# A change to a kernel

A Trainium2 kernel in raw Bass. Each change is traced through the code before it is run; then its result is given, and at the end why.

## The kernel

This version passes the check below.

~~~python
from contextlib import ExitStack
import concourse.bass as bass
from concourse import mybir
ALU = mybir.AluOpType
ACT = mybir.ActivationFunctionType
AX_X = mybir.AxisListType.X
F32 = mybir.dt.float32
F32R = mybir.dt.float32r
P = 128
LN_EPS = 1e-5
RMS_EPS = 1e-6
NSTACK = 3
LAG = 13
PV_LAG = LAG + 2
C_LAG = PV_LAG + 16
A_FROM = 9
A_PER_X = 4
M_FROM = 56
M_EVERY = 1
T_FROM = 80
T_EVERY = 2
NEARLY = 3
WARM = 12
NSPLIT = 3
NRAW = 3
def bank_uses(pairs):
    place = {}
    for banks, uses in pairs:
        for n, use in enumerate(uses):
            place[use] = (banks[n % len(banks)], n // len(banks))
    return place
def flamingo_block(nc, x_tiles, ctx_T, attn_w, ffn_w, expert_w, out, NB, L):
    D = x_tiles.shape[2]
    DC, _, LK = ctx_T.shape
    NEXP, _, EW = expert_w.shape
    NE = NEXP - 1
    FF = EW // 3
    NT = NB * L // P
    TB = L // P
    KC = LK // P
    DH = 8
    NH = D // DH
    NG = NH // 2
    NQ = NH // 4
    SCALE_X = float(D) ** -0.5
    SCALE_H = float(DH) ** -0.5
    NHEADS = NB * NH
    HALF = NB * L // 2
    scratch = nc.dram_tensor("split_scratch", [NB, 2, 2, 2, DH, NG, L], F32, kind="Internal").ap()
    SLOTS_X = NT + 5
    misc_at = {}
    for b in range(NB):
        misc_at.setdefault(16 * b + 9, []).append(("mT0", b))
        misc_at.setdefault(16 * b + 17, []).append(("mT1", b))
        steps = [(0, "uT"), (2, "cT"), (4, "wo"), (5, "square"), (7, "h2"), (8, "h2T"), (10, "router")]
        if b % 2:
            steps += [(11, "route_exp1"), (12, "route_top"), (14, "route_exp2"), (15, "route_weights")]
        for off, step in steps:
            misc_at.setdefault(16 * b + C_LAG + off, []).append((step, b))
    SLOTS_A = max(misc_at) + 1
    items = ([(e, 0) for e in range(NEARLY)] + [(e, h) for e in range(NEARLY, NEXP) for h in range(2)]
             + [(e, 1) for e in range(NEARLY)])
    NI = len(items)
    load_of = [0]
    for n in range(1, NI):
        load_of.append(load_of[-1] + (items[n][0] != items[n - 1][0]))
    NLOAD = load_of[-1] + 1
    expert_of = {load: e for load, (e, h) in zip(load_of, items)}
    last_item_of = {load: n for n, load in enumerate(load_of)}
    thirds = [(n, k) for n in range(NI) for k in range(3)] + [(NI, 2)]
    order = [("x", i) for i in range(A_FROM)]
    a = 0
    for i in range(A_FROM, SLOTS_X):
        order += [("x", i)] + [("a", a + j) for j in range(A_PER_X)]
        a += A_PER_X
    early = 0
    for i in range(a, SLOTS_A):
        order.append(("a", i))
        due = M_FROM <= i < T_FROM and (i - M_FROM) % M_EVERY == 0 or i >= T_FROM and (i - T_FROM) % T_EVERY == 0
        if due and early < 3 * NEARLY:
            order.append(("m", early))
            early += 1
    NTANH = -(-early // 3)
    order += [("m", i) for i in range(early, len(thirds))]
    def use_before(n, b):
        return order.index(("m", 3 * (n + 1) + 2)) < order.index(("a", 16 * b + C_LAG + 4))
    pair_uses = {"turn": [("xnT", 0)], "proj": [("k", 0), ("v", 0), ("q", 0)], "sum": [], "misc": []}
    for stage, i in order:
        if stage == "x":
            if i < NT:
                pair_uses["sum"].append(("s", i))
            if 0 <= i - 2 < NT:
                pair_uses["misc"].append(("o", i - 2))
            b = i // 2 + 1
            if i < NT and b < NB:
                if i % 2 == 0:
                    pair_uses["proj"] += [("k", b), ("v", b)]
                else:
                    pair_uses["turn"].append(("xnT", b))
                    pair_uses["proj"].append(("q", b))
            if 0 <= i - 1 < NT:
                pair_uses["turn"].append(("pT", i - 1))
            if i >= 5 and i % 2 == 1 and (i - 5) // 2 < NB:
                pair_uses["turn"].append(("hT", (i - 5) // 2))
            if i >= 6 and i % 2 == 0 and (i - 6) // 2 < NB:
                pair_uses["proj"] += [("qk2", (i - 6) // 2), ("v2", (i - 6) // 2)]
        if stage == "a":
            if i < NHEADS:
                pair_uses["turn"].append(("max", i))
            if 0 <= i - LAG < NHEADS:
                pair_uses["proj"].append(("exp", i - LAG))
            if 0 <= i - PV_LAG < NHEADS and (i - PV_LAG) % 4 == 0:
                pair_uses["sum"].append(("pv", (i - PV_LAG) // 4))
            for step, b in misc_at.get(i, []):
                if step == "uT":
                    pair_uses["misc"] += [("uT", b, 0), ("uT", b, 1)]
                elif step in ("mT0", "mT1"):
                    pair_uses["misc"].append(("mT", b, int(step[2])))
                elif step in ("cT", "wo", "h2T", "router"):
                    pair_uses["misc"].append((step, b))
        if stage == "m":
            n, k = thirds[i]
            if k < 2:
                pair_uses["turn"].append(("gate", n, k))
                pair_uses["proj"].append(("up", n, k))
            elif n >= 1:
                pair_uses["sum"].append(("down", n - 1))
    place = bank_uses([((0, 1), pair_uses["turn"]), ((2, 3), pair_uses["proj"]),
                       ((4, 5), pair_uses["sum"]), ((6, 7), pair_uses["misc"])])
    with ExitStack() as ctx:
        def sb(name, shape, dt=F32):
            return ctx.enter_context(nc.sbuf_tensor(name, shape, dt))
        def sem(name):
            return ctx.enter_context(nc.semaphore(name))
        banks = [ctx.enter_context(nc.psum_tensor(f"bank{i}", [P, 512], F32)) for i in range(8)]
        filled = [sem(f"filled{i}") for i in range(8)]
        emptied = [sem(f"emptied{i}") for i in range(8)]
        ident = sb("ident", [P, P])
        tg = sb("tg", [P, 2])
        warm = sb("warm", [P, 512], F32R)
        attn_s = sb("attn_s", [P, 4 * D + 4])
        Wk_s, Wv_s, Wq_s, bv_row = (attn_s[:, i * D:(i + 1) * D] for i in range(4))
        bk_s, bq_s = attn_s[:, 4 * D:4 * D + 1], attn_s[:, 4 * D + 1:4 * D + 2]
        gates = attn_s[:, 4 * D + 2:4 * D + 4]
        ffn_s = sb("ffn_s", [P, 4 * D + NE + 2])
        wqk = ffn_s[:, 0:2 * D].rearrange("k (i m) -> k i m", i=2)
        wv_s, wo_s = ffn_s[:, 2 * D:3 * D], ffn_s[:, 3 * D:4 * D]
        router_s = ffn_s[:, 4 * D:4 * D + NE]
        n1_s, n2_s = ffn_s[:, 4 * D + NE:4 * D + NE + 1], ffn_s[:, 4 * D + NE + 1:4 * D + NE + 2]
        router_pad = sb("router_pad", [D, P])
        xs = sb("xs", [P, NT, D])
        x1 = sb("x1", [P, NT, D])
        y = sb("y", [P, NT, D])
        ctxT = sb("ctxT", [DC, NB, LK])
        kT = sb("kT", [D, NB, LK])
        vx = sb("vx", [P, NB * KC, D])
        qT = sb("qT", [D, NB, L])
        xnT = sb("xnT", [D, NB, L])
        probs = sb("probs", [P, 2, LK])
        probsT = sb("probsT", [P, 2, KC, P])
        bn6 = sb("bn6", [P, 2, NT, 6])
        mv = sb("mv", [P, 2, NT, 2])
        small = sb("small", [P, 12, NT])
        neg_half = sb("neg_half", [P, 2, TB])
        ms2 = sb("ms2", [P, NT])
        split = sb("split", [P, 2, 2, 2, L], F32R)
        vh = sb("vh", [P, NT, NH, 32])
        q_st = sb("q_st", [P, NSTACK, NG, L], F32R)
        k_st = sb("k_st", [P, NSTACK, NH, L], F32R)
        mxs = sb("mxs", [P, NB, TB, NH])
        negmT = sb("negmT", [NH // 2, 2, L], F32R)
        ep = sb("ep", [P, 3, TB, L])
        u = probsT[:].rearrange("p n c t -> p (n c t)").rearrange("p (g s) -> p g s", g=NQ)
        rden = sb("rden", [P, TB, NH])
        cn = sb("cn", [P, TB, NH, DH])
        cT = sb("cT", [D, L])
        h2 = sb("h2", [P, TB, D])
        h2T = probs[:].rearrange("p n s -> p (n s)").rearrange("p (b s) -> p b s", b=NB)
        h2hi, h2lo = sb("h2hi", [D, NB * L], F32R), sb("h2lo", [D, NB * L], F32R)
        rt = sb("rt", [P, 12, NT, NE])
        rs = sb("rs", [P, 12, NT])
        widx = sb("widx", [P, NE])
        cw = sb("cw", [P, NT, NE])
        raw = sb("raw", [P, NRAW, 3, FF])
        whi, wlo = sb("whi", [D, NSPLIT, 2, FF], F32R), sb("wlo", [D, NSPLIT, 2, FF], F32R)
        silu = kT[:].rearrange("p b t -> p (b t)").rearrange("p (n f t) -> p n f t", n=2, f=2)
        act_t = vx[:].rearrange("p a d -> p (a d)").rearrange("p (n f t) -> p n f t", n=2, f=2)
        ld_x = [sem(f"ld_x{i}") for i in range(2)]
        ld_ctx = [sem(f"ld_ctx{i}") for i in range(2)]
        ld_attn, ld_ffn = sem("ld_attn"), sem("ld_ffn")
        ld_raw = [sem(f"ld_raw{e}") for e in range(NRAW)]
        pads_copied = sem("pads_copied")
        scratch_written = [sem(f"scratch_written{b}") for b in range(NB)]
        stacked = [sem(f"stacked{b}") for b in range(NB)]
        m_placed = [sem(f"m_placed{i}") for i in range(2 * NB)]
        out_stored = sem("out_stored")
        pool_step, dve_step = sem("pool_step"), sem("dve_step")
        ident_ready, tg_ready, xb_ready = sem("ident_ready"), sem("tg_ready"), sem("xb_ready")
        router_ready, vh_ready, zeros_ready, pick_ready = sem("router_ready"), sem("vh_ready"), sem("zeros_ready"), sem("pick_ready")
        m_rows_zero = sem("m_rows_zero")
        xn_ready, hs_ready, hi_ready = sem("xn_ready"), sem("hs_ready"), sem("hi_ready")
        nb_ready = sem("nb_ready")
        norm1_in, norm1_out, norm2_in, norm2_out, norm3_out = (
            sem("norm1_in"), sem("norm1_out"), sem("norm2_in"), sem("norm2_out"), sem("norm3_out"))
        ms2_ready, h2_ready, h2s_ready, w_split = sem("ms2_ready"), sem("h2_ready"), sem("h2s_ready"), sem("w_split")
        tanh_ready, warm_ready = sem("tanh_ready"), sem("warm_ready")
        pv_heads, route_in, route_exp = sem("pv_heads"), sem("route_in"), sem("route_exp")
        def b_of(use):
            return banks[place[use][0]]
        def may_fill(eng, use):
            bank, before = place[use]
            if before:
                eng.wait_ge(emptied[bank], before)
        def full(use):
            return filled[place[use][0]]
        def is_full(eng, use):
            bank, before = place[use]
            eng.wait_ge(filled[bank], before + 1)
        def free(use):
            return emptied[place[use][0]]
        def is_read(eng, use):
            bank, before = place[use]
            eng.wait_ge(emptied[bank], before + 1)
        def pv_done(eng, n):
            if n % 4 == 3:
                is_full(eng, ("pv", n // 4))
            else:
                eng.wait_ge(pv_heads, 3 * (n // 4) + n % 4 + 1)
        block = ctx.enter_context(nc.Block())
        def load_raw(sp, w):
            sp.dma_start(raw[:, w % NRAW].rearrange("p k f -> p (k f)"),
                         expert_w[expert_of[w]]).then_inc(ld_raw[w % NRAW], 16)
        def stack(sp, b):
            s = b % NSTACK
            is_read(sp, ("qk2", b))
            for qk in range(2):
                for part in range(2):
                    sp.dma_start(scratch[b, qk, :, part].rearrange("p d g s -> p (d g) s"),
                                 split[:, b % 2, part, qk, :].bitcast(F32)).then_inc(scratch_written[b], 16)
            sp.wait_ge(scratch_written[b], 64)
            if b == 0:
                sp.wait_ge(zeros_ready, 1)
                sp.wait_ge(pick_ready, 1)
            elif b >= NSTACK:
                sp.wait_ge(m_rows_zero, b - NSTACK + 1)
            for p in range(2):
                for a in range(2):
                    r = 32 * p + 16 * a
                    q_src = scratch[b, 0, p, a].rearrange("d g s -> d (g s)").unsqueeze(0).broadcast_to([2, DH, NG * L])
                    sp.dma_start(q_st[r:r + 16, s].rearrange("r g s -> r (g s)").bitcast(F32),
                                 q_src).then_inc(stacked[b], 16)
                    k_src = scratch[b, 1, p].rearrange("c d g s -> (c d) g s")
                    sp.dma_start(k_st[r:r + 16, s, p::2, :].bitcast(F32), k_src).then_inc(stacked[b], 16)
        def place_m(sp, b, half):
            is_read(sp, ("mT", b, half))
            is_read(sp, ("max", NH * b + 8 * half + 7))
            i, r = 2 * b + half, 64 + 8 * half
            src = negmT[:, i % 2, :].bitcast(F32).unsqueeze(1).broadcast_to([NH // 2, NG // 2, L])
            sp.dma_start(q_st[r:r + 8, b % NSTACK, 4 * half:4 * half + 4, :].bitcast(F32), src).then_inc(m_placed[i], 16)
        @block.sync
        def _(sp):
            sp.dma_start(ctxT[:, 0:1], ctx_T[:, 0:1]).then_inc(ld_ctx[0], 16)
            sp.dma_start(attn_s[:], attn_w).then_inc(ld_attn, 16)
            sp.dma_start(xs[:, 0:4], x_tiles[:, 0:4]).then_inc(ld_x[0], 16)
            sp.dma_start(xs[:, 4:8], x_tiles[:, 4:8]).then_inc(ld_x[1], 16)
            sp.dma_start(ctxT[:, 1:4], ctx_T[:, 1:4]).then_inc(ld_ctx[1], 16)
            sp.dma_start(ffn_s[:], ffn_w).then_inc(ld_ffn, 16)
            for e in range(NRAW):
                load_raw(sp, e)
            sp.wait_ge(zeros_ready, 1)
            sp.wait_ge(pick_ready, 1)
            k_words, q_words = k_st[:].bitcast(F32), q_st[:].bitcast(F32)
            for s in range(1, NSTACK):
                sp.dma_start(k_words[0:32, s, 1::2], k_words[0:32, 0, 1::2]).then_inc(pads_copied, 16)
                sp.dma_start(k_words[32:64, s, 0::2], k_words[32:64, 0, 0::2]).then_inc(pads_copied, 16)
                sp.dma_start(k_words[64:P, s], k_words[64:P, 0]).then_inc(pads_copied, 16)
                sp.dma_start(q_words[64:P, s], q_words[64:P, 0]).then_inc(pads_copied, 16)
            sp.wait_ge(pads_copied, 64 * (NSTACK - 1))
            stack(sp, 0)
            stack(sp, 1)
            place_m(sp, 0, 0)
            stack(sp, 2)
            place_m(sp, 0, 1)
            place_m(sp, 1, 0)
            stack(sp, 3)
            for i in range(3, 8):
                place_m(sp, i // 2, i % 2)
            for w in range(NRAW, NLOAD):
                is_full(sp, ("down", last_item_of[w - NRAW]))
                load_raw(sp, w)
            for h in range(2):
                is_read(sp, ("down", max(n for n, it in enumerate(items) if it[1] == h)))
                sp.dma_start(out[:, h * 4:h * 4 + 4], x1[:, h * 4:h * 4 + 4]).then_inc(out_stored, 16)
            sp.wait_ge(out_stored, 32)
        @block.gpsimd
        def _(pool):
            done = [0]
            def step(ins):
                done[0] += 1
                ins.then_inc(pool_step, 1)
                pool.wait_ge(pool_step, done[0])
            step(nc.gpsimd.memset(ident[:], 0.0))
            nc.gpsimd.affine_select(out=ident[:], in_=ident[:], compare_op=ALU.not_equal, fill=1.0, base=0,
                                    pattern=[[-1, P]], channel_multiplier=1).then_inc(ident_ready, 1)
            step(nc.gpsimd.memset(neg_half[:], -0.5))
            nc.gpsimd.memset(router_pad[:], 0.0).then_inc(pool_step, 1)
            for i in range(NE):
                last = nc.gpsimd.memset(widx[:, i:i + 1], float(NE - i))
            last.then_inc(pool_step, 1)
            done[0] += 2
            pool.wait_ge(ident_ready, 1)
            k_words = k_st[:, 0].bitcast(F32)
            pool.wait_ge(pool_step, done[0])
            step(nc.gpsimd.memset(k_words[0:32, 1::2], 0.0))
            step(nc.gpsimd.memset(k_words[32:64, 0::2], 0.0))
            nc.gpsimd.memset(q_st[64:P, 0].bitcast(F32), 0.0).then_inc(zeros_ready, 1)
            pool.wait_ge(zeros_ready, 1)
            def norm1(b):
                ts = slice(b * TB, (b + 1) * TB)
                pool.wait_ge(norm1_in, b + 1)
                nc.gpsimd.tensor_tensor(small[:, 8, ts], small[:, 0, ts], neg_half[:, 0], ALU.pow).then_inc(norm1_out, 1)
            def norm2(b):
                ts = slice(b * TB, (b + 1) * TB)
                pool.wait_ge(norm2_in, b + 1)
                nc.gpsimd.tensor_tensor(small[:, 5:7, ts], small[:, 3:5, ts], neg_half[:], ALU.pow).then_inc(norm2_out, 1)
            def norm3(b):
                ts = slice(b * TB, (b + 1) * TB)
                pool.wait_ge(ms2_ready, TB * (b + 1))
                step(nc.gpsimd.tensor_scalar(small[:, 7, ts], ms2[:, ts], RMS_EPS, None, ALU.add))
                nc.gpsimd.tensor_tensor(small[:, 11, ts], small[:, 7, ts], neg_half[:, 0], ALU.pow).then_inc(norm3_out, 1)
            for b in range(NB):
                norm1(b)
            pool.wait_ge(ld_attn, 16)
            pool.wait_ge(tg_ready, 1)
            step(nc.gpsimd.tensor_scalar(bv_row, bv_row, tg[:, 0:1], None, ALU.mult))
            for b in range(NB):
                pool.wait_ge(ld_x[b // 2], 16)
                pool.wait_ge(xn_ready, b + 1)
                xb = xs[:, b * TB:(b + 1) * TB, :]
                nc.gpsimd.tensor_tensor(xb, xb, bv_row.unsqueeze(1).broadcast_to([P, TB, D]),
                                        ALU.add).then_inc(xb_ready, 1)
            pool.wait_ge(ld_ffn, 16)
            pool.wait_ge(pool_step, done[0])
            nc.gpsimd.tensor_copy(router_pad[:, 0:NE], router_s).then_inc(router_ready, 1)
            step(nc.gpsimd.memset(vh[:, 0:4], 0.0))
            step(nc.gpsimd.memset(vh[:, 4:8], 0.0))
            nc.gpsimd.memset(vh[:, :, :, DH:DH + 1], 1.0).then_inc(vh_ready, 1)
            def split_weights(w):
                pool.wait_ge(ld_raw[w % NRAW], 16 * (w // NRAW + 1))
                if w >= NSPLIT:
                    is_full(pool, ("up", last_item_of[w - NSPLIT], 1))
                step(nc.gpsimd.tensor_copy(whi[:, w % NSPLIT], raw[:, w % NRAW, 0:2]))
                nc.gpsimd.tensor_tensor(wlo[:, w % NSPLIT], raw[:, w % NRAW, 0:2], whi[:, w % NSPLIT].bitcast(F32),
                                        ALU.subtract).then_inc(w_split, 1)
            norm2(0)
            split_weights(0)
            norm2(1)
            split_weights(1)
            norm2(2)
            norm2(3)
            split_weights(2)
            def split_h2(b):
                is_read(pool, ("h2T", b))
                step(nc.gpsimd.tensor_copy(h2hi[:, b * L:(b + 1) * L], h2T[:, b, :]))
                nc.gpsimd.tensor_tensor(h2lo[:, b * L:(b + 1) * L], h2T[:, b, :],
                                        h2hi[:, b * L:(b + 1) * L].bitcast(F32), ALU.subtract).then_inc(h2s_ready, 1)
            for b in range(NB - NSTACK):
                is_read(pool, ("exp", NH * (b + 1) - 1))
                pool.wait_ge(w_split, NSPLIT)
                nc.gpsimd.memset(q_st[64:96, b % NSTACK].bitcast(F32), 0.0).then_inc(m_rows_zero, 1)
                pool.wait_ge(m_rows_zero, b + 1)
            ahead = NSPLIT
            for b in range(NB):
                norm3(b)
                split_h2(b)
                while ahead < NLOAD and (b == NB - 1 or use_before(last_item_of[ahead - NSPLIT], b + 1)):
                    split_weights(ahead)
                    ahead += 1
        @block.scalar
        def _(act):
            act.wait_ge(ld_attn, 16)
            nc.scalar.activation(tg[:], gates, ACT.Tanh).then_inc(tg_ready, 1)
            def kv(b):
                is_full(act, ("k", b))
                nc.scalar.activation(kT[:, b, :], b_of(("k", b))[:], ACT.Identity,
                                     bias=bk_s).then_inc(free(("k", b)), 1)
                is_full(act, ("v", b))
                nc.scalar.copy(vx[:, b * KC:(b + 1) * KC, :].rearrange("p c d -> p (c d)"),
                               b_of(("v", b))[:]).then_inc(free(("v", b)), 1)
            act.wait_ge(ident_ready, 1)
            pick = ident[64:P, 64:64 + NH].unsqueeze(2).broadcast_to([64, NH, L])
            kv(0)
            nc.scalar.copy(k_st[64:P, 0, :, :], pick).then_inc(pick_ready, 1)
            def x_slot(slot):
                i = slot
                if i < NT:
                    act.wait_ge(nb_ready, i + 1)
                    if i >= 2:
                        is_full(act, ("pT", i - 2))
                    nc.scalar.activation(probs[:, i % 2, :], b_of(("s", i))[:], ACT.Exp, bias=small[:, 1, i:i + 1],
                                         scale=SCALE_X, accum_out=small[:, 2, i:i + 1]).then_inc(free(("s", i)), 1)
                    if i % 2 == 0 and i // 2 + 1 < NB:
                        kv(i // 2 + 1)
                i = slot - 1
                if 0 <= i < NT:
                    is_full(act, ("pT", i))
                    if i >= 2:
                        is_full(act, ("o", i - 2))
                    nc.scalar.copy(probsT[:, i % 2].rearrange("p c t -> p (c t)"),
                                   b_of(("pT", i))[:]).then_inc(free(("pT", i)), 1)
                if slot >= 5 and slot % 2 == 1 and (slot - 5) // 2 < NB:
                    b = (slot - 5) // 2
                    is_full(act, ("hT", b))
                    if b == 0:
                        act.wait_ge(ld_ffn, 16)
                    nc.scalar.activation(xnT[:, b, :], b_of(("hT", b))[:, 0:L], ACT.Copy,
                                         scale=n1_s).then_inc(free(("hT", b)), 1)
                if slot >= 6 and slot % 2 == 0 and (slot - 6) // 2 < NB:
                    b = (slot - 6) // 2
                    is_full(act, ("qk2", b))
                    if b >= 2:
                        act.wait_ge(scratch_written[b - 2], 64)
                    nc.scalar.copy(split[:, b % 2, 0].rearrange("p q s -> p (q s)"),
                                   b_of(("qk2", b))[:]).then_inc(hi_ready, 1)
                    is_full(act, ("v2", b))
                    if b == 0:
                        act.wait_ge(vh_ready, 1)
                    nc.scalar.copy(vh[:, b * TB:(b + 1) * TB, :, 0:DH],
                                   b_of(("v2", b))[:, 0:TB * D].rearrange("p (t h d) -> p t h d", t=TB, h=NH)
                                   ).then_inc(free(("v2", b)), 1)
            def misc(step, b):
                if step in ("mT0", "mT1"):
                    half = int(step[2])
                    i, use = 2 * b + half, ("mT", b, half)
                    is_full(act, use)
                    if i >= 2:
                        act.wait_ge(m_placed[i - 2], 16)
                    nc.scalar.mul(negmT[:, i % 2, :], b_of(use)[0:NH // 2, 0:L], -1.0).then_inc(free(use), 1)
                if step == "cT":
                    is_full(act, ("cT", b))
                    nc.scalar.copy(cT[:], b_of(("cT", b))[:, 0:L]).then_inc(free(("cT", b)), 1)
                if step == "square":
                    is_read(act, ("wo", b))
                    if b >= 1:
                        is_full(act, ("h2T", b - 1))
                    for j in range(TB):
                        i = b * TB + j
                        last = nc.scalar.activation(h2[:, j, :], y[:, i, :], ACT.Square, scale=float(D) ** -0.5,
                                                    accum_out=ms2[:, i:i + 1])
                        last.then_inc(ms2_ready, 1)
                if step == "h2T":
                    is_full(act, ("h2T", b))
                    nc.scalar.activation(h2T[:, b, :], b_of(("h2T", b))[:, 0:L], ACT.Copy,
                                         scale=n2_s).then_inc(free(("h2T", b)), 1)
                ts = slice(4 * (b // 2), 4 * (b // 2) + 4)
                if step == "route_exp1":
                    act.wait_ge(route_in, 2 * (b // 2) + 1)
                    nc.scalar.activation(rt[:, 3, ts, :], rt[:, 2, ts, :], ACT.Exp).then_inc(route_exp, 1)
                if step == "route_exp2":
                    act.wait_ge(route_in, 2 * (b // 2) + 2)
                    nc.scalar.activation(rs[:, 7, ts], rs[:, 6, ts], ACT.Exp).then_inc(route_exp, 1)
            def a_slot(slot):
                n = slot - LAG
                if 0 <= n < NHEADS:
                    is_full(act, ("exp", n))
                    if n >= 3:
                        pv_done(act, n - 3)
                    nc.scalar.activation(ep[:, n % 3].rearrange("p t s -> p (t s)"), b_of(("exp", n))[:],
                                         ACT.Exp, scale=SCALE_H).then_inc(free(("exp", n)), 1)
                n = slot - PV_LAG - 1
                if 0 <= n < NHEADS and n % 4 == 3:
                    g = n // 4
                    is_full(act, ("pv", g))
                    if g >= NQ:
                        is_full(act, ("uT", g // NQ - 1, 1))
                    nc.scalar.copy(u[:, g % NQ, :], b_of(("pv", g))[:, 0:L]).then_inc(free(("pv", g)), 1)
                for step, b in misc_at.get(slot, []):
                    misc(step, b)
            def m_third(n, k):
                if k == 2:
                    return
                is_full(act, ("gate", n, k))
                if n >= 2:
                    is_read(act, ("up", n - 2, k))
                if n < NTANH:
                    nc.scalar.activation(silu[:, n % 2, k, :], b_of(("gate", n, k))[:], ACT.Tanh,
                                         scale=0.5).then_inc(tanh_ready, 1)
                else:
                    nc.scalar.activation(silu[:, n % 2, k, :], b_of(("gate", n, k))[:],
                                         ACT.Silu).then_inc(free(("gate", n, k)), 1)
            for stage, i in order:
                if stage == "x":
                    x_slot(i)
                elif stage == "a":
                    a_slot(i)
                else:
                    m_third(*thirds[i])
        @block.vector
        def _(dve):
            done = [0]
            def step(ins):
                done[0] += 1
                ins.then_inc(dve_step, 1)
                dve.wait_ge(dve_step, done[0])
            def norm_stats(k, b, src):
                for i in range(b * TB, (b + 1) * TB):
                    last = nc.vector.bn_stats(bn6[:, k, i, :], src[:, i, :])
                    last.then_inc(dve_step, 1)
                done[0] += TB
                dve.wait_ge(dve_step, done[0])
                for i in range(b * TB, (b + 1) * TB):
                    last = nc.vector.bn_aggr(mv[:, k, i, :], bn6[:, k, i, :])
                    last.then_inc(dve_step, 1)
                done[0] += TB
                dve.wait_ge(dve_step, done[0])
            def first_stats(b):
                dve.wait_ge(ld_x[b // 2], 16)
                norm_stats(0, b, xs)
                ts = slice(b * TB, (b + 1) * TB)
                nc.vector.tensor_scalar(small[:, 0, ts], mv[:, 0, ts, 1], LN_EPS, None, ALU.add).then_inc(norm1_in, 1)
            def first_norm(b):
                dve.wait_ge(norm1_out, b + 1)
                for i in range(b * TB, (b + 1) * TB):
                    last = nc.vector.tensor_scalar(y[:, i, :], xs[:, i, :], mv[:, 0, i, 0:1], small[:, 8, i:i + 1],
                                                   ALU.subtract, ALU.mult)
                last.then_inc(xn_ready, 1)
            def xn_turn(b):
                is_full(dve, ("xnT", b))
                nc.vector.tensor_copy(xnT[:, b, :], b_of(("xnT", b))[:, 0:L]).then_inc(free(("xnT", b)), 1)
            def q_bias(b):
                if b == 0:
                    dve.wait_ge(ld_attn, 16)
                is_full(dve, ("q", b))
                nc.vector.tensor_scalar(qT[:, b, :], b_of(("q", b))[:, 0:L], bq_s, None,
                                        ALU.add).then_inc(free(("q", b)), 1)
            nc.vector.memset(warm[:].bitcast(F32), 0.0).then_inc(warm_ready, 1)
            first_stats(0)
            first_stats(1)
            first_norm(0)
            xn_turn(0)
            first_norm(1)
            q_bias(0)
            def second_stats(b):
                ts = slice(b * TB, (b + 1) * TB)
                norm_stats(1, b, x1)
                step(nc.vector.tensor_scalar(small[:, 3, ts], mv[:, 1, ts, 1], LN_EPS, None, ALU.add))
                step(nc.vector.reciprocal(small[:, 0, ts], small[:, 3, ts]))
                step(nc.vector.tensor_tensor(small[:, 4, ts], mv[:, 1, ts, 1], small[:, 0, ts], ALU.mult))
                nc.vector.tensor_scalar(small[:, 4, ts], small[:, 4, ts], RMS_EPS, None, ALU.add).then_inc(norm2_in, 1)
            def second_norm(b):
                dve.wait_ge(norm2_out, b + 1)
                for i in range(b * TB, (b + 1) * TB):
                    last = nc.vector.tensor_scalar(y[:, i, :], x1[:, i, :], mv[:, 1, i, 0:1], small[:, 5, i:i + 1],
                                                   ALU.subtract, ALU.mult)
                    last.then_inc(dve_step, 1)
                done[0] += TB
                dve.wait_ge(dve_step, done[0])
                for i in range(b * TB, (b + 1) * TB):
                    last = nc.vector.tensor_scalar(xs[:, i, :], y[:, i, :], small[:, 6, i:i + 1], None, ALU.mult)
                last.then_inc(hs_ready, 1)
            def x_slot(slot):
                i = slot
                if i < NT:
                    is_full(dve, ("s", i))
                    step(nc.vector.reduce_max(small[:, 7, i:i + 1], b_of(("s", i))[:], AX_X))
                    nc.vector.tensor_scalar(small[:, 1, i:i + 1], small[:, 7, i:i + 1], -SCALE_X, None,
                                            ALU.mult).then_inc(nb_ready, 1)
                    b = i // 2 + 1
                    if i % 2 == 0 and b + 1 < NB:
                        first_stats(b + 1)
                    if i % 2 == 1 and b < NB:
                        xn_turn(b)
                        if b + 1 < NB:
                            first_norm(b + 1)
                        q_bias(b)
                i = slot - 2
                if 0 <= i < NT:
                    is_read(dve, ("s", i))
                    if i == 0:
                        dve.wait_ge(tg_ready, 1)
                    step(nc.vector.reciprocal(small[:, 9, i:i + 1], small[:, 2, i:i + 1]))
                    step(nc.vector.tensor_scalar(small[:, 10, i:i + 1], small[:, 9, i:i + 1], tg[:, 0:1], None, ALU.mult))
                    dve.wait_ge(xb_ready, i // TB + 1)
                    is_full(dve, ("o", i))
                    nc.vector.scalar_tensor_tensor(out=x1[:, i, :], in0=b_of(("o", i))[:, 0:D],
                                                   scalar=small[:, 10, i:i + 1], in1=xs[:, i, :],
                                                   op0=ALU.mult, op1=ALU.add).then_inc(free(("o", i)), 1)
                    if i % TB == TB - 1:
                        for t in range(TB):
                            is_read(dve, ("o", i - t))
                        second_stats(i // TB)
                if slot >= 4 and slot % 2 == 0 and (slot - 4) // 2 < NB:
                    second_norm((slot - 4) // 2)
                if slot >= 6 and slot % 2 == 0 and (slot - 6) // 2 < NB:
                    b = (slot - 6) // 2
                    dve.wait_ge(hi_ready, b + 1)
                    nc.vector.tensor_tensor(split[:, b % 2, 1].rearrange("p q s -> p (q s)"), b_of(("qk2", b))[:],
                                            split[:, b % 2, 0].rearrange("p q s -> p (q s)").bitcast(F32),
                                            ALU.subtract).then_inc(free(("qk2", b)), 1)
            def routing(kind, h):
                ts = slice(4 * h, 4 * h + 4)
                wide = [P, 4, NE]
                def spread(col):
                    return rs[:, col, ts].unsqueeze(2).broadcast_to(wide)
                lg, d1, ex, pr, eq, key, oh1, p2, oh2 = (rt[:, c, ts, :] for c in (1, 2, 3, 4, 5, 6, 7, 8, 9))
                order = widx[:].unsqueeze(1).broadcast_to(wide)
                if kind == "router":
                    is_read(dve, ("router", 2 * h + 1))
                    step(nc.vector.tensor_reduce(rs[:, 0, ts], lg, AX_X, ALU.max))
                    nc.vector.tensor_tensor(d1, lg, spread(0), ALU.subtract).then_inc(route_in, 1)
                if kind == "route_top":
                    dve.wait_ge(route_exp, 2 * h + 1)
                    step(nc.vector.tensor_reduce(rs[:, 1, ts], ex, AX_X, ALU.add))
                    step(nc.vector.reciprocal(rs[:, 2, ts], rs[:, 1, ts]))
                    step(nc.vector.tensor_tensor(pr, ex, spread(2), ALU.mult))
                    step(nc.vector.tensor_reduce(rs[:, 3, ts], pr, AX_X, ALU.max))
                    step(nc.vector.tensor_tensor(eq, pr, spread(3), ALU.is_equal))
                    step(nc.vector.tensor_tensor(key, eq, order, ALU.mult))
                    step(nc.vector.tensor_reduce(rs[:, 4, ts], key, AX_X, ALU.max))
                    step(nc.vector.tensor_tensor(oh1, order, spread(4), ALU.is_equal))
                    step(nc.vector.scalar_tensor_tensor(out=p2, in0=oh1, scalar=-2.0, in1=pr, op0=ALU.mult, op1=ALU.add))
                    step(nc.vector.tensor_reduce(rs[:, 5, ts], p2, AX_X, ALU.max))
                    nc.vector.tensor_tensor(rs[:, 6, ts], rs[:, 5, ts], rs[:, 3, ts], ALU.subtract).then_inc(route_in, 1)
                    step(nc.vector.tensor_tensor(eq, p2, spread(5), ALU.is_equal))
                    step(nc.vector.tensor_tensor(key, eq, order, ALU.mult))
                    step(nc.vector.tensor_reduce(rs[:, 8, ts], key, AX_X, ALU.max))
                    step(nc.vector.tensor_tensor(oh2, order, spread(8), ALU.is_equal))
                if kind == "route_weights":
                    dve.wait_ge(route_exp, 2 * h + 2)
                    step(nc.vector.tensor_scalar(rs[:, 9, ts], rs[:, 7, ts], 1.0, None, ALU.add))
                    step(nc.vector.reciprocal(rs[:, 10, ts], rs[:, 9, ts]))
                    step(nc.vector.tensor_scalar(rs[:, 10, ts], rs[:, 10, ts], tg[:, 1:2], None, ALU.mult))
                    step(nc.vector.tensor_tensor(rs[:, 11, ts], rs[:, 10, ts], rs[:, 7, ts], ALU.mult))
                    step(nc.vector.tensor_tensor(oh1, oh1, spread(10), ALU.mult))
                    step(nc.vector.tensor_tensor(oh2, oh2, spread(11), ALU.mult))
                    step(nc.vector.tensor_tensor(cw[:, ts, :], oh1, oh2, ALU.add))
            def misc(kind, b):
                ts = slice(b * TB, (b + 1) * TB)
                if kind == "uT":
                    for j in range(TB):
                        is_full(dve, ("uT", b, j))
                        heads = b_of(("uT", b, j))[:].rearrange("p (h c) -> p h c", c=32)
                        step(nc.vector.reciprocal(rden[:, j, :], heads[:, :, DH]))
                        if b >= 1 and j == 0:
                            is_full(dve, ("cT", b - 1))
                        last = nc.vector.tensor_tensor(cn[:, j], heads[:, :, 0:DH],
                                                       rden[:, j, :].unsqueeze(2).broadcast_to([P, NH, DH]), ALU.mult)
                        last.then_inc(free(("uT", b, j)), 1)
                if kind == "wo":
                    is_full(dve, ("wo", b))
                    yb = y[:, ts, :].rearrange("p t d -> p (t d)")
                    nc.vector.tensor_tensor(yb, b_of(("wo", b))[:, 0:TB * D], yb, ALU.add).then_inc(free(("wo", b)), 1)
                    is_read(dve, ("wo", b))
                    xb = x1[:, ts, :].rearrange("p t d -> p (t d)")
                    step(nc.vector.scalar_tensor_tensor(out=xb, in0=yb, scalar=tg[:, 1:2], in1=xb,
                                                        op0=ALU.mult, op1=ALU.add))
                if kind == "h2":
                    dve.wait_ge(norm3_out, b + 1)
                    for j in range(TB):
                        i = b * TB + j
                        last = nc.vector.tensor_scalar(h2[:, j, :], y[:, i, :], small[:, 11, i:i + 1], None, ALU.mult)
                    last.then_inc(h2_ready, 1)
                if kind == "router":
                    is_full(dve, ("router", b))
                    logits = b_of(("router", b))[:, 0:TB * P].rearrange("p (t e) -> p t e", t=TB)[:, :, 0:NE]
                    nc.vector.tensor_copy(rt[:, 1, ts, :], logits).then_inc(free(("router", b)), 1)
                    if b % 2:
                        routing(kind, b // 2)
                if kind in ("route_top", "route_weights"):
                    routing(kind, b // 2)
            def a_slot(slot):
                n = slot
                if n < NHEADS:
                    is_full(dve, ("max", n))
                    nc.vector.tensor_reduce(mxs[:, n // NH, :, n % NH],
                                            b_of(("max", n))[:].rearrange("p (t s) -> p t s", t=TB),
                                            AX_X, ALU.max).then_inc(free(("max", n)), 1)
                for kind, b in misc_at.get(slot, []):
                    misc(kind, b)
            def accumulate(n):
                e, h = items[n]
                is_full(dve, ("down", n))
                for j in range(4):
                    i = 4 * h + j
                    c = tg[:, 1:2] if e == 0 else cw[:, i, e - 1:e]
                    last = nc.vector.scalar_tensor_tensor(out=x1[:, i, :], in0=b_of(("down", n))[:, j * D:(j + 1) * D],
                                                          scalar=c, in1=x1[:, i, :], op0=ALU.mult, op1=ALU.add)
                last.then_inc(free(("down", n)), 1)
            def m_third(n, k):
                if k < 2:
                    gated, up, out_t = silu[:, n % 2, k, :], ("up", n, k), act_t[:, n % 2, k, :]
                    if n < NTANH:
                        dve.wait_ge(tanh_ready, 2 * n + k + 1)
                        nc.vector.scalar_tensor_tensor(out=gated, in0=gated, scalar=1.0, in1=b_of(("gate", n, k))[:],
                                                       op0=ALU.add, op1=ALU.mult).then_inc(free(("gate", n, k)), 1)
                    is_read(dve, ("gate", n, k))
                    is_full(dve, up)
                    if n >= 2:
                        is_full(dve, ("down", n - 2))
                    if n < NTANH:
                        nc.vector.scalar_tensor_tensor(out=out_t, in0=gated, scalar=0.5, in1=b_of(up)[:],
                                                       op0=ALU.mult, op1=ALU.mult).then_inc(free(up), 1)
                    else:
                        nc.vector.tensor_tensor(out_t, gated, b_of(up)[:], ALU.mult).then_inc(free(up), 1)
                elif n >= 1:
                    if n >= 2:
                        is_read(dve, ("down", n - 2))
                    accumulate(n - 1)
            for stage, i in order:
                if stage == "x":
                    x_slot(i)
                elif stage == "a":
                    a_slot(i)
                else:
                    m_third(*thirds[i])
        @block.tensor
        def _(pe):
            def written(use):
                is_read(pe, use)
            def kv(b):
                pe.wait_ge(ld_ctx[min(b, 1)], 16)
                may_fill(pe, ("k", b))
                pe.matmul(b_of(("k", b))[:], Wk_s[0:DC], ctxT[:, b, :], start=True, stop=True).then_inc(full(("k", b)), 1)
                may_fill(pe, ("v", b))
                for c in range(KC):
                    last = pe.matmul(b_of(("v", b))[:, c * D:(c + 1) * D], ctxT[:, b, c * P:(c + 1) * P], Wv_s[0:DC],
                                     start=True, stop=True)
                last.then_inc(full(("v", b)), 1)
            def xn_turn(b):
                pe.wait_ge(xn_ready, b + 1)
                may_fill(pe, ("xnT", b))
                for j in range(TB):
                    last = pe.transpose(b_of(("xnT", b))[:, j * P:(j + 1) * P], y[:, b * TB + j, :], ident[:])
                last.then_inc(full(("xnT", b)), 1)
            def q_proj(b):
                written(("xnT", b))
                may_fill(pe, ("q", b))
                pe.matmul(b_of(("q", b))[:, 0:L], Wq_s, xnT[:, b, :], start=True, stop=True
                          ).then_inc(full(("q", b)), 1)
            pe.wait_ge(ident_ready, 1)
            pe.wait_ge(warm_ready, 1)
            for i in range(WARM):
                pe.matmul(b_of(("k", 0))[:], warm[:, 0:P], warm[:], start=True, stop=True)
            pe.wait_ge(ld_attn, 16)
            kv(0)
            xn_turn(0)
            q_proj(0)
            def x_slot(slot):
                i = slot
                if i < NT:
                    b = i // TB
                    if i % TB == 0:
                        written(("k", b))
                        written(("q", b))
                    may_fill(pe, ("s", i))
                    pe.matmul(b_of(("s", i))[:], qT[:, b, (i % TB) * P:(i % TB + 1) * P], kT[:, b, :],
                              start=True, stop=True).then_inc(full(("s", i)), 1)
                i = slot - 2
                if 0 <= i < NT:
                    written(("pT", i))
                    written(("v", i // TB))
                    may_fill(pe, ("o", i))
                    for c in range(KC):
                        last = pe.matmul(b_of(("o", i))[:, 0:D], probsT[:, i % 2, c, :], vx[:, (i // TB) * KC + c, :],
                                         start=(c == 0), stop=(c == KC - 1))
                    last.then_inc(full(("o", i)), 1)
                b = slot // 2 + 1
                if slot < NT and b < NB:
                    if slot % 2 == 0:
                        kv(b)
                    else:
                        xn_turn(b)
                        q_proj(b)
                i = slot - 1
                if 0 <= i < NT:
                    written(("s", i))
                    may_fill(pe, ("pT", i))
                    for c in range(KC):
                        last = pe.transpose(b_of(("pT", i))[:, c * P:(c + 1) * P], probs[:, i % 2, c * P:(c + 1) * P],
                                            ident[:])
                    last.then_inc(full(("pT", i)), 1)
                if slot >= 5 and slot % 2 == 1 and (slot - 5) // 2 < NB:
                    b = (slot - 5) // 2
                    pe.wait_ge(hs_ready, b + 1)
                    may_fill(pe, ("hT", b))
                    for j in range(TB):
                        last = pe.transpose(b_of(("hT", b))[:, j * P:(j + 1) * P], xs[:, b * TB + j, :], ident[:])
                    last.then_inc(full(("hT", b)), 1)
                if slot >= 6 and slot % 2 == 0 and (slot - 6) // 2 < NB:
                    b = (slot - 6) // 2
                    written(("hT", b))
                    if b == 0:
                        pe.wait_ge(ld_ffn, 16)
                    may_fill(pe, ("qk2", b))
                    for i in range(2):
                        last = pe.matmul(b_of(("qk2", b))[:, i * L:(i + 1) * L], wqk[:, i, :], xnT[:, b, :],
                                         start=True, stop=True)
                    last.then_inc(full(("qk2", b)), 1)
                    may_fill(pe, ("v2", b))
                    for j in range(TB):
                        last = pe.matmul(b_of(("v2", b))[:, j * D:(j + 1) * D], xnT[:, b, j * P:(j + 1) * P], wv_s,
                                         start=True, stop=True)
                    last.then_inc(full(("v2", b)), 1)
            def misc(step, b):
                if step in ("mT0", "mT1"):
                    half = int(step[2])
                    use = ("mT", b, half)
                    is_read(pe, ("max", NH * b + 8 * half + 7))
                    may_fill(pe, use)
                    for j in range(TB):
                        last = pe.transpose(b_of(use)[0:NH // 2, j * P:(j + 1) * P],
                                            mxs[:, b, j, 8 * half:8 * half + 8], ident[:])
                    last.then_inc(full(use), 1)
                if step == "uT":
                    is_read(pe, ("pv", NQ * (b + 1) - 1))
                    for j in range(TB):
                        may_fill(pe, ("uT", b, j))
                        for g in range(NQ):
                            last = pe.transpose(b_of(("uT", b, j))[:, g * P:(g + 1) * P], u[:, g, j * P:(j + 1) * P],
                                                ident[:])
                        last.then_inc(full(("uT", b, j)), 1)
                if step == "cT":
                    for j in range(TB):
                        written(("uT", b, j))
                    may_fill(pe, ("cT", b))
                    for j in range(TB):
                        last = pe.transpose(b_of(("cT", b))[:, j * P:(j + 1) * P], cn[:, j].rearrange("p h d -> p (h d)"),
                                            ident[:])
                    last.then_inc(full(("cT", b)), 1)
                if step == "wo":
                    written(("cT", b))
                    may_fill(pe, ("wo", b))
                    for j in range(TB):
                        last = pe.matmul(b_of(("wo", b))[:, j * D:(j + 1) * D], cT[:, j * P:(j + 1) * P], wo_s,
                                         start=True, stop=True)
                    last.then_inc(full(("wo", b)), 1)
                if step == "h2T":
                    pe.wait_ge(h2_ready, b + 1)
                    may_fill(pe, ("h2T", b))
                    for j in range(TB):
                        last = pe.transpose(b_of(("h2T", b))[:, j * P:(j + 1) * P], h2[:, j, :], ident[:])
                    last.then_inc(full(("h2T", b)), 1)
                if step == "router":
                    is_read(pe, ("h2T", b))
                    if b == 0:
                        pe.wait_ge(router_ready, 1)
                    may_fill(pe, ("router", b))
                    for j in range(TB):
                        last = pe.matmul(b_of(("router", b))[:, j * P:(j + 1) * P], h2T[:, b, j * P:(j + 1) * P],
                                         router_pad[:], start=True, stop=True)
                    last.then_inc(full(("router", b)), 1)
            def a_slot(slot):
                n = slot
                if n < NHEADS:
                    b, h = n // NH, n % NH
                    if h == 0:
                        pe.wait_ge(stacked[b], 128)
                    may_fill(pe, ("max", n))
                    for j in range(TB):
                        last = pe.matmul(b_of(("max", n))[:, j * L:(j + 1) * L],
                                         q_st[:, b % NSTACK, h // 2, j * P:(j + 1) * P],
                                         k_st[:, b % NSTACK, h, :], start=True, stop=True)
                    last.then_inc(full(("max", n)), 1)
                n = slot - LAG
                if 0 <= n < NHEADS:
                    b, h = n // NH, n % NH
                    if h % 8 == 0:
                        pe.wait_ge(m_placed[2 * b + h // 8], 16)
                    may_fill(pe, ("exp", n))
                    for j in range(TB):
                        last = pe.matmul(b_of(("exp", n))[:, j * L:(j + 1) * L],
                                         k_st[:, b % NSTACK, h, j * P:(j + 1) * P],
                                         q_st[:, b % NSTACK, h // 2, :], start=True, stop=True)
                    last.then_inc(full(("exp", n)), 1)
                n = slot - PV_LAG
                if 0 <= n < NHEADS:
                    b, h = n // NH, n % NH
                    is_read(pe, ("exp", n))
                    if h == 0:
                        written(("v2", b))
                    if n % 4 == 0:
                        may_fill(pe, ("pv", n // 4))
                    r = 32 * (n % 4)
                    for j in range(TB):
                        last = pe.matmul(b_of(("pv", n // 4))[r:r + 32, 0:L], vh[:, b * TB + j, h, :], ep[:, n % 3, j, :],
                                         start=(j == 0), stop=(j == TB - 1), tile_position=(0, r))
                    last.then_inc(pv_heads if n % 4 < 3 else full(("pv", n // 4)), 1)
                for step, b in misc_at.get(slot, []):
                    misc(step, b)
            def down_proj(n):
                is_read(pe, ("up", n, 1))
                may_fill(pe, ("down", n))
                for j in range(4):
                    for f in range(2):
                        last = pe.matmul(b_of(("down", n))[:, j * D:(j + 1) * D], act_t[:, n % 2, f, j * P:(j + 1) * P],
                                         raw[:, load_of[n] % NRAW, 2, f * D:(f + 1) * D], start=(f == 0), stop=(f == 1))
                last.then_inc(full(("down", n)), 1)
            def m_third(n, k):
                if k == 2:
                    if n >= 1:
                        down_proj(n - 1)
                    return
                h = items[n][1]
                w = load_of[n]
                pe.wait_ge(w_split, w + 1)
                pe.wait_ge(h2s_ready, 2 * h + 2)
                hs, fs = slice(h * HALF, (h + 1) * HALF), slice(k * P, (k + 1) * P)
                for i, use in ((0, ("gate", n, k)), (1, ("up", n, k))):
                    may_fill(pe, use)
                    bank = b_of(use)
                    pe.matmul(bank[:], whi[:, w % NSPLIT, i, fs], h2hi[:, hs], start=True, stop=False)
                    pe.matmul(bank[:], whi[:, w % NSPLIT, i, fs], h2lo[:, hs], start=False, stop=False)
                    last = pe.matmul(bank[:], wlo[:, w % NSPLIT, i, fs], h2hi[:, hs], start=False, stop=True)
                    last.then_inc(full(use), 1)
            for stage, i in order:
                if stage == "x":
                    x_slot(i)
                elif stage == "a":
                    a_slot(i)
                else:
                    m_third(*thirds[i])
def kernel(**inputs):
    import numpy as np
    import concourse.bacc as _bacc
    from concourse import mybir as _mybir
    from concourse.bass_utils import run_bass_kernel_spmd as _run
    get = {k.removeprefix("L0_"): np.asarray(v) for k, v in inputs.items()}
    x, context = get["x"], get["ctx_768"]
    NB, L, D = x.shape
    NE = get["ffn_router_w"].shape[1]
    DC, f32 = context.shape[2], x.dtype
    def rows(a):
        return np.broadcast_to(a.reshape(1, -1), (D, a.size))
    def whole(a):
        return np.concatenate([a, np.zeros((D - a.shape[0], a.shape[1]), f32)])
    def by_parity(w):
        return w.reshape(D, 8, 2, 8).transpose(0, 2, 3, 1).reshape(D, D)
    col = lambda a: a.reshape(D, 1)
    attn_w = np.concatenate([whole(get["xattn_Wk"]), whole(get["xattn_Wv"]), get["xattn_Wq"], rows(get["xattn_bv"]),
                             col(get["xattn_bk"]), col(get["xattn_bq"]), rows(get["g_xattn"]), rows(get["g_ffn"])], 1)
    ffn_w = np.concatenate([by_parity(get["ffn_wq"]), by_parity(get["ffn_wk"]), get["ffn_wv"], get["ffn_wo"],
                            get["ffn_router_w"], col(get["ffn_norm1_w"]), col(get["ffn_norm2_w"])], 1)
    def expert(gate, up, down):
        return np.concatenate([gate, up, down.reshape(2, D, D).transpose(1, 0, 2).reshape(D, 2 * D)], 1)
    expert_w = np.stack([expert(get["ffn_sh_gate"], get["ffn_sh_up"], get["ffn_sh_down"])]
                        + [expert(get["ffn_e_gate"][e], get["ffn_e_up"][e], get["ffn_e_down"][e]) for e in range(NE)])
    arrays = {
        "x_tiles": x.reshape(NB * L // D, D, D).transpose(1, 0, 2),
        "ctx_T": context.transpose(2, 0, 1),
        "attn_w": attn_w,
        "ffn_w": ffn_w,
        "expert_w": expert_w,
    }
    arrays = {k: np.ascontiguousarray(a) for k, a in arrays.items()}
    nc = _bacc.Bacc("TRN2", target_bir_lowering=False, num_devices=1)
    args = [nc.dram_tensor(k, a.shape, _mybir.dt.from_np(a.dtype), kind="ExternalInput").ap() for k, a in arrays.items()]
    out = nc.dram_tensor("out_0_dram", arrays["x_tiles"].shape, _mybir.dt.from_np(f32), kind="ExternalOutput").ap()
    flamingo_block(nc, *args, out, NB, L)
    r = _run(nc, [arrays], core_ids=[0])
    return r.results[0]["out_0_dram"].transpose(1, 0, 2).reshape(NB, L, D)
~~~

## The check

Each version is built for the chip and then run in the instruction-level simulator with its race detector on. The run must end, and the outputs must be finite and agree with the reference within bounds. A version can fail by a data race, a semaphore race, a deadlock, NaN or inf, wrong values, a read of memory that it has not written, or a refusal by the build. The simulator fills memory that was never written with NaN and refuses most reads of bytes that still belong to an earlier tile.

## Change 1, to the kernel above

~~~diff
--- before.py
+++ after.py
@@ -16,10 +16,10 @@
 A_FROM = 9
 A_PER_X = 4
 M_FROM = 56
-M_EVERY = 1
+M_EVERY = 2
 T_FROM = 80
 T_EVERY = 2
-NEARLY = 3
+NEARLY = 5
 WARM = 12
 NSPLIT = 3
 NRAW = 3
~~~

### Trace

1. The diff, in order.
- `M_EVERY` 1 to 2: early expert thirds follow every second "a" slot from 56. This alters `order`, the bank places and `use_before`.
- `NEARLY` 3 to 5: this alters `items`, `load_of`, `expert_of`, `last_item_of`, the early limit (15) and `NTANH`. It touches `raw`, `whi`, `wlo`, `silu`, `act_t`, the "sum" banks and `w_split`.

2. The split layout gives L=256, NB=4, D=128, NH=16, NHEADS=64, NT=8 and C_LAG=31. `SLOTS_A` is 48+31+15+1=95. Due slots are 56, 58 … 78 (m0 to m11), then 80, 82 and 84 (m12 to m14). So early=15 and `NTANH`=5. m2, m5, m8, m11 and m14 follow slots 60, 66, 72, 78 and 84.

3. Items are (0..4,0), then pairs for experts 5 and up, then (0..4,1). The expert count is set by the input, which is not printed. With nine, NI=18 as before, and loads number 14: 5+4+5. With five, the middle is empty and (4,0),(0,1) are still separate loads. Each expert gets each half once. Below five, `expert_w` would be overrun, but nothing printed suggests that.

4. Are early inputs ready? m0 needs `h2s_ready` 2. `h2T` for b=1 is slot 16+31+8=55, before 56. Tokens 0 to 3 have their `wo` residual at slot 51. `accumulate(0)` at m5 uses `tg`; `accumulate(1)` at m8 (slot 72) reads `cw`, written at route_weights, slot 62, through `step`. All early items have h=0, so `x1[:, 4:8]`, still pending for b=2,3, is untouched.

5. Can the Pool stop on a weight split while attention needs it? `use_before(n,b)` compares m(3n+5) with slots 67 (b=2) and 83 (b=3).
- After b=0: m5 against slot 51, no split.
- After b=1: m5 follows 66, before 67, so load 3 is split before `norm3(2)`. n=1 gives m8 at 72, so it stops there.
- After b=2: m8 and m11 precede 83, so loads 4 and 5 are split. m14 follows 84, so it stops.

6. Split 3 needs load 3, which SP issues after all `place_m` calls and `is_full(sp, ("down", 0))`. The last `place_m` needs max 63 (slot 63) and mT(3,1) at slot 65. down(0) is issued at m5, after slot 66. None of that needs `norm3(2)`, whose first consumer is h2 at slot 70. Splits 4 and 5 need down(1) at 72 and down(2) at 78, while `norm3(3)` is first needed at slot 86. No cycle forms.

7. Do later consumers receive their weights? Item 3 starts at m9, slot 74, after split 3. Item 4 starts at m12, slot 80; split 4 follows split_h2(2) (slot 71) and down(1) (slot 72). Item 5 starts at m15, and load 5 depends on down(2). In the single-item tail, load w needs down(last item of the load three back), issued at least one item before w begins.

8. Sum banks, alternating: pv12 at 63, d0 at 66, pv13 at 67, pv14 at 71, d1 at 72, pv15 at 75, d2 at 78, d3 at 84. The tight case is pv13 against pv12. PE reaches it in slot 67, and ACT empties pv12 in slot 67 after exp(54), which PE issues earlier in that slot. The same holds for pv15 after pv14. pv14 needs d0, accumulated at m5. d2 needs d1, accumulated at m8. d3 needs pv15, copied at 79. Open pv groups never share their bank with a down: that one takes the other bank, or waits in `may_fill`.

9. Five tanh items: does a `silu` half get reused early? ACT at n>=2 holds `is_read(act, ("up", n - 2, k))`. DVE waits `tanh_ready` at 2n+k+1, up to 10, then frees the gate itself. Item 5 is the first Silu and waits for up(3). `act_t` reuse waits on down(n-2) full. The tanh form times 0.5 equals silu, so values agree.

10. `raw` reuse: SP waits down of the load three back; PE had waited for its `w_split`, so the Pool read is also ordered. `whi`/`wlo` reuse waits on up(last item,1), issued after that load's other gate and up matmuls, and matmuls complete in program order according to the Trainium skill's TensorE page. Those `filled` counts rise only from PE.

11. Output: half 0 waits for its own last item, (8,0) at index 11; half 1 for index 17. `accumulate(n-1)` is preceded by a wait on down(n-2), so the `x1` updates are ordered. No tensor shape changes.

12. Nothing found fails. The riskiest dependency is the Pool taking split 3 before `norm3(2)`. It is closed by `use_before` placing m5 ahead of slot 67 and by the last `place_m` needing only slot 65. The forecast is a pass.

Verdict before the run: it passes the check (chance of passing: 90 in 100).

### Result

The version passed the check.

## Why change 1 passed

A near version deadlocked:

~~~text
DeadlockException: Deadlock detected!
simulate(): machine quiescent with 48 timeline(s) still parked — deadlock:
  core 0 I-1402: parked on SemWait { wait: SyncWait { sync_type: semaphore, id: 105, ant_name: Some("filled5"), wait_mode: sem_ge_imm, wait_value: Some(13), wait_reg: None }, receive_overhead_ns: 7 }
  core 0 I-162: parked on SemWait { wait: SyncWait { sync_type: semaphore, id: 105, ant_name: Some("filled5"), wait_mode: sem_ge_imm, wait_value: Some(13), wait_reg: None }, receive_overhead_ns: 0 }
[cut]
~~~

From that version to this one:

~~~diff
--- before.py
+++ after.py
@@ -17,5 +17,5 @@
 A_PER_X = 4
 M_FROM = 56
-M_EVERY = 1
+M_EVERY = 2
 T_FROM = 80
 T_EVERY = 2
~~~

The easiest place to break is a down product taking a sum bank just after a pv group. PE's `may_fill(pe, ("down", n))` needs ACT's copy of that group, and `a_slot` does the copy after `is_full(act, ("exp", n))`.

In the near version `M_EVERY = 1` puts m14, with down(3), after slot 70. The "sum" list gives pv13 index 23 and down(3) index 25, both bank 5, so down(3) needs `emptied[5]` at 12. PE fills pv13 in slot 70. ACT copies it in slot 71, but only after exp(58), which PE issues in slot 71, behind down(3). PE and ACT wait on each other.

The message shows `filled5` awaited at 13, exactly down(3)'s fill. The two waiters are likely DVE in `accumulate(3)` and SP before load 6; PE and ACT lie in the cut part.

With `M_EVERY = 2`, down(1) is index 24 in bank 4, after slot 72. It needs pv13, copied in slot 71, whose exp(58) PE has already issued. down(3) is index 27 in bank 5, after slot 84, and needs pv15, copied in slot 79. The deciding rule comes from the code: PE, ACT and DVE each follow `order`, and `may_fill` waits for the previous user of the bank.

On a chip. No chip run of this version is shown, and a pass in the simulator leaves that open.

The trace in hindsight. The forecast was right. Step 8 decided it: "d3 needs pv15, copied at 79" is correct and closes the bank that hung in the near version. It lists d1 at 72 but does not check its predecessor, pv13, copied by ACT in slot 71, one slot earlier. Its closing words, "or waits in `may_fill`", do not close a risk by themselves, since such a wait is the near version's deadlock. Step 12 ranks split 3 before `norm3(2)` as riskiest; that wait closes, and the near version's hang lies elsewhere. Step 3 rests on an expert count that is not printed. The pass settles that doubt for the input checked.

To carry over. When a change moves work within a shared issue order that also assigns PSUM banks, recompute each use's predecessor in its bank. Check that the engine emptying it can reach that read without an instruction that the waiting engine issues later.
